# A change to a kernel

A Trainium2 kernel in raw Bass. Each change is traced through the code before it is run; then its result is given, and at the end why.

## The inputs

From the reference program:

~~~python
kernel_name = 'mk_adaln_ffn_d4_seqx_r8_6ba9fa'
~~~

The reference program's inputs, by name, type and shape:

~~~text
x: float32 [64, 32, 128]
cond_8: float32 [64, 8]
L0_cond_weight: float32 [8, 128, 128]
L0_cond_mask: float32 [128, 128]
L0_cond_bias: float32 [128]
L0_ffn_Wg: float32 [8, 128]
L0_ffn_ln_scale: float32 [8, 128]
L0_ffn_ln_bias: float32 [8, 128]
L0_ffn_W1: float32 [8, 128, 32]
L0_ffn_b1: float32 [8, 32]
L0_ffn_W2: float32 [8, 32, 128]
L0_ffn_b2: float32 [8, 128]
L1_cond_skill_gate: float32 [8, 128, 512]
L1_cond_skill_up: float32 [8, 128, 512]
L1_cond_skill_down: float32 [8, 512, 128]
L1_cond_shared_gate: float32 [128, 512]
L1_cond_shared_up: float32 [128, 512]
L1_cond_shared_down: float32 [512, 128]
L1_ffn_gate_w: float32 [128, 32]
L1_ffn_shared_gate_w: float32 [128, 256]
L1_ffn_shared_up_w: float32 [128, 256]
L1_ffn_shared_down_w: float32 [256, 128]
L1_ffn_routed_gate_w: float32 [32, 128, 256]
L1_ffn_routed_up_w: float32 [32, 128, 256]
L1_ffn_routed_down_w: float32 [32, 256, 128]
L2_cond_W_base: float32 [128, 128]
L2_cond_b_base: float32 [128]
L2_cond_As: float32 [8, 16, 128]
L2_cond_Bs: float32 [8, 128, 16]
L2_ffn_weight: float32 [128, 128]
L2_ffn_ln_gamma: float32 [128]
L2_ffn_ln_beta: float32 [128]
L3_cond_W_up: float32 [8, 256, 128]
L3_cond_b_up: float32 [8, 256]
L3_cond_W_gate: float32 [8, 256, 128]
L3_cond_b_gate: float32 [8, 256]
L3_cond_W_down: float32 [8, 128, 256]
L3_cond_b_down: float32 [8, 128]
L3_ffn_k0: bool [256, 512]
L3_ffn_k1: bool [512, 512]
L3_ffn_k2: bool [512, 128]
L3_ffn_s0: float32 []
L3_ffn_s1: float32 []
L3_ffn_s2: float32 []
~~~

## The kernel

This version passes the check below. Parts that the changes do not touch are left out, as marked.

~~~python
from contextlib import ExitStack
import numpy as np
import concourse.bass as bass
from concourse import mybir
F32 = mybir.dt.float32
F32R = mybir.dt.float32r
BF16 = mybir.dt.bfloat16
I32 = mybir.dt.int32
U8 = mybir.dt.uint8
ALU = mybir.AluOpType
ACT = mybir.ActivationFunctionType
AX_X = mybir.AxisListType.X
P = 128
NSEQ, SEQ = 64, 32
NTOK = NSEQ * SEQ
NT = NTOK // P
SPT = P // SEQ
CH = 512
NC = NTOK // CH
TPC = CH // P
E = 8
H0 = 32
I1 = 512
EF, IF = 32, 256
# ... lines 25 to 27 left out
def worst_groups(rows, experts, size):
    return (rows + experts * (size - 1)) // size
G1 = worst_groups(2 * NSEQ, E, SPT)
GF = worst_groups(NTOK, EF, P)
# ... lines 32 to 38 left out
RING = 6
MAGIC = 1.5 * 2.0 ** 23
def f32_constants():
    p = np.arange(P)[:, None]
    q = np.arange(P)[None, :]
    return {
# ... lines 45 to 49 left out
        "place": np.tile(np.arange(SPT * G1)[None, :], (P, 1)),
        "group": np.tile(np.arange(max(G1, GF, G3))[None, :], (P, 1)),
        "steps_seq": np.tile(SPT * np.arange(NSEQ // SPT)[None, :], (P, 1)),
        "rev": np.tile(EF - np.arange(EF)[None, :], (P, 1)),
# ... lines 54 to 58 left out
        "inner": np.tile((np.arange(EF * NT)[None, :] % NT != 0), (P, 1)),
    }
def bf16_constants():
    p = np.arange(P)[:, None]
    q = np.arange(P)[None, :]
    return {
        "ident": (p == q),
        "before": (p < q),
        "ones": np.ones((P, P)),
        "quad": np.concatenate([(q // SEQ == r) & (p >= 0) for r in range(SPT)], 1),
        "pair": np.concatenate([p * (q // SEQ == r) for r in range(SPT)], 1),
        "spread": np.repeat(np.arange(E)[None, :] == p, H0, 1),
    }
def packed(parts, dtype):
    at, where = 0, {}
    for name, a in parts.items():
        where[name] = (at, a.shape[1])
        at += a.shape[1]
    return np.ascontiguousarray(np.concatenate([np.asarray(a, np.float32) for a in parts.values()], 1)).astype(dtype), where
def constants():
    return packed(f32_constants(), np.float32), packed(bf16_constants(), mybir.dt.np(BF16))
class Lane:
    def __init__(self, sem):
        self.sem, self.count, self.todo, self.passed = sem, 0, [], {}
    def do(self, make, *waits):
        self.wait(*waits)
        self.count += 1
        self.todo.append(lambda e: make(e).then_inc(self.sem, 1))
        return (self.sem, self.count)
    def go(self, make, *waits):
        self.wait(*waits)
        self.todo.append(make)
    def wait(self, *waits):
        for w in waits:
            if w is None:
                continue
            if isinstance(w, list):
                self.wait(*w)
                continue
            sem, value = w
            if self.passed.get(id(sem), 0) < value:
                self.passed[id(sem)] = value
                self.todo.append(lambda e, sem=sem, value=value: e.wait_ge(sem, value))
    def last(self):
        return (self.sem, self.count) if self.count else None
    def play(self, e):
        for make in self.todo:
            make(e)
class Arrivals:
    def __init__(self, sem):
        self.sem, self.count = sem, 0
    def dma(self, lane, make, *waits):
        lane.wait(*waits)
        self.count += 16
        lane.todo.append(lambda e: make(e).then_inc(self.sem, 16))
        return (self.sem, self.count)
def bc(ap, n):
    return ap.unsqueeze(2).broadcast_to([ap.shape[0], ap.shape[1], n])
def bm(ap, m):
    return ap.unsqueeze(1).broadcast_to([ap.shape[0], m, ap.shape[1]])
def split(ap, m):
    return ap.rearrange("p (m n) -> p m n", m=m)
def tiles_of(ap):
    return ap.rearrange("(t p) d -> p t d", p=P)
def run(steps):
    last = None
    for last in steps:
        pass
    return last
def last_of(steps):
    last = None
    for last in steps:
        yield
    return last
def interleave(chains, first):
    chains, now = list(zip(chains, first)), 0
    while chains:
        chains = [(c, at) for c, at in chains if now < at or next(c, run) is not run]
        now += 1
class Core:
    pass
def start(nc, ctx, A, out, where32, where16):
    core = Core()
    core.nc, core.ctx, core.A, core.out = nc, ctx, A, out
    core.where32, core.where16 = where32, where16
    core.pe, core.act, core.dve, core.pool, core.sp = (
        Lane(semaphore(core, "done_" + n)) for n in ("pe", "act", "dve", "pool", "sp"))
    core.arrivals = {}
    memory(core)
    return core
def semaphore(core, name):
    return core.ctx.enter_context(core.nc.semaphore(name))
def arrival(core, name):
    if name not in core.arrivals:
        core.arrivals[name] = Arrivals(semaphore(core, "moved_" + name))
    return core.arrivals[name]
def move(core, lane, name, to, of, *waits):
    return arrival(core, name).dma(lane, lambda e: e.dma_start(to, of), *waits)
def gather(core, name, to, of, index, *waits):
    at = bass.IndirectOffsetOnAxis(index, 0)
    return arrival(core, name).dma(core.pool, lambda e: e.indirect_dma_start(to, None, of, at), *waits)
def scatter(core, name, to, index, of, *waits):
    at = bass.IndirectOffsetOnAxis(index, 0)
    return arrival(core, name).dma(core.pool, lambda e: e.indirect_dma_start(to, at, of, None), *waits)
def memory(core):
# ... lines 164 to 166 left out
    core.ctx.enter_context(nc.sbuf_tensor("arena", [P, (nc.sbuf_bytes_remaining - 128) // 4], F32))
    size_of = {F32: 4, F32R: 4, BF16: 2, I32: 4, U8: 1}
    top = [base]
    def put(name, shape, dt=F32, at=top):
        tensor = nc.alloc_sbuf_tensor_at(name, shape, dt, offset=at[0])
        at[0] += -(-int(np.prod(shape[1:])) * size_of[dt] // 32) * 32
        return tensor
    core.cst = put("cst", [P, sum(n for _, n in core.where32.values())])
    core.csb = put("csb", [P, sum(n for _, n in core.where16.values())], BF16)
    core.x_tok = put("x_tok", [P, NT, P])
    core.mix = put("mix", [P, NT, P])
    core.xT = put("xT", [P, NTOK])
    core.small = put("small", [P, 1376])
    core.ints = put("ints", [P, 3 * G1 + 2 * G3 + 2 * NT + GF], I32)
    core.hotb1 = put("hotb1", [P, E], BF16)
    core.hotb3 = put("hotb3", [P, E], BF16)
    core.at1 = put("at1", [P, SPT * G1], BF16)
    core.at3 = put("at3", [P, SPT * G3], BF16)
    core.rows = put("rows", [P, RING, P])
    core.rowsT = put("rowsT", [P, 3, P])
    core.gated = put("gated", [P, 2, I1])
    core.hid = put("hid", [P, 2, I1])
    core.hidT = put("hidT", [P, 2, I1])
    core.compared = put("compared", [P, NT * EF])
    core.hotF = put("hotF", [P, NT * EF], BF16)
    at = [top[0]]
    core.counts, core.running = put("counts", [P, NT * EF], at=at), put("running", [P, NT * EF], at=at)
    core.chosen = put("chosen", [P, 2, 2, CH])
    assert at[0] <= top[0] - 2 * CH * 4
    core.result = put("result", [P, 3, P])
    feed = top[0]
    core.w1f = put("w1f", [P, (EF + 1) * W1F])
    core.late = -(-(top[0] + (E + 1) * W1C * 4 - end) // (W1F * 4))
    mixture = top[0] - core.late * W1F * 4
    top = [mixture]
    core.w1c = put("w1c", [P, (E + 1) * W1C], at=top)
    assert top[0] <= end and core.late > 0
    at = [feed]
    core.l0w = put("l0w", [P, (E + 1) * P], at=at)
    core.maskT = core.l0w[:, E * P:]
    core.cond_all = put("cond_all", [P, E * NSEQ], at=at)
    core.scaled = put("scaled", [P, 2, E, CH], at=at)
    core.l0p = put("l0p", [P, L0P], at=at)
    core.w10, core.w20 = core.l0p[:, 0:E * H0], split(core.l0p[:, E * H0:E * H0 + 2 * P], 2)
    core.lnsT, core.wg0, core.b10, core.l0b = (core.l0p[:, L0P - b:L0P - a] for a, b in (
        (E + 3, 3 * E + 3), (3, E + 3), (1, 3), (0, 1)))
    core.b10s = put("b10s", [P, 2], at=at)
    core.w10s = put("w10s", [P, E * H0], at=at)
    core.w10b = put("w10b", [P, E * H0], at=at)
    core.b20 = put("b20", [E, 3 * P], at=at)
    core.b20p = put("b20p", [E, 3 * P], BF16, at=at)
    core.oh0 = put("oh0", [P, NT * E], BF16, at=at)
    core.ohT = put("ohT", [E, NTOK], BF16, at=at)
    core.h0 = put("h0", [P, 2, 2, CH], at=at)
    core.yT = put("yT", [P, NTOK], at=at)
    core.xhat = put("xhat", [P, NT, P], at=at)
    assert at[0] <= mixture, (at[0], mixture)
    core.bhi = put("bhi", [P, 2, 4 * CH], F32R, at=[mixture])
    core.blo = put("blo", [P, 2, 4 * CH], F32R, at=[mixture + 8 * CH * 4])
    at = [mixture + core.late * W1F * 4]
    core.w3c = put("w3c", [P, E * W3C], at=at)
    core.bias3 = put("bias3", [3, E * W3C], BF16, at=at)
    core.adaT = put("adaT", [P, P], at=at)
    core.wbT = put("wbT", [P, P], at=at)
    core.adbT = put("adbT", [P, P], at=at)
    core.bb2 = put("bb2", [P, P], at=at)
    core.lng2 = put("lng2", [P, 2], at=at)
    core.wraw = put("wraw", [P, P], at=at)
    core.s3 = put("s3", [P, 3], at=at)
    assert at[0] <= end, (at[0], end)
    at = [feed]
    core.wq = put("wq", [P, P], at=at)
    core.b3 = put("b3", [E, B3C], at=at)
    core.b3rest = put("b3rest", [E, 2 * B3C], at=at)
    core.b3p = put("b3p", [E, 3 * B3C], BF16, at=at)
    core.hsT = put("hsT", [P, NC, CH], at=at)
    core.kraw = put("kraw", [P, 2 * F3 + 4 * F3 + 4 * P], U8, at=at)
    core.w3a = put("w3a", [P, F3], F32R, at=at)
    core.w3b = put("w3b", [P, 4 * F3], F32R, at=at)
    core.w3d = put("w3d", [P, 4 * P], F32R, at=at)
    core.uhi = put("uhi", [P, 2, CH], F32R, at=at)
    core.ulo = put("ulo", [P, 2, CH], F32R, at=at)
    core.kf = put("kf", [P, 2 * F3], at=[at[0]])
    core.ahi = put("ahi", [P, 2, 4 * CH], F32R, at=at)
    core.alo = put("alo", [P, 2, 4 * CH], F32R, at=at)
    assert at[0] <= mixture, (at[0], mixture)
    core.bank = [core.ctx.enter_context(nc.psum_tensor(f"bank{i}", [P, CH], F32)) for i in range(8)]
    core.freed = [None] * 8
    core.small_at = core.ints_at = 0
    core.rows_free, core.rowsT_free, core.result_sent = [None] * RING, [None] * 3, [None] * 3
    core.gated_free, core.hid_free, core.hidT_free = [None] * 2, [None] * 2, [None] * 2
    def dram(name, n):
        return nc.dram_tensor(name, [n, P], F32).ap()
    core.x1_rows = dram("x1_rows", NTOK)
    core.mix1_rows = dram("mix1_rows", SPILL1 + P * G1)
    core.sorted_rows = dram("sorted_rows", P * GF)
    core.ffn1_rows = dram("ffn1_rows", P * GF)
    core.x3_rows = dram("x3_rows", NTOK)
    core.mix3_rows = dram("mix3_rows", P * G3)
def c32(core, name, rows=P):
    at, n = core.where32[name]
    return core.cst[0:rows, at:at + n]
def c16(core, name, rows=P):
    at, n = core.where16[name]
    return core.csb[0:rows, at:at + n]
def some(core, n):
    core.small_at += n
    assert core.small_at <= core.small.shape[1], core.small_at
    return core.small[:, core.small_at - n:core.small_at]
def some_ints(core, n):
    core.ints_at += n
    assert core.ints_at <= core.ints.shape[1], core.ints_at
    return core.ints[:, core.ints_at - n:core.ints_at]
def first_loads(core):
    A, sp, act = core.A, core.sp, core.act
    core.got_maps = move(core, act, "l0w", core.l0w[:, :], A["l0w"])
    core.got_xT = [move(core, sp if c % 2 == 0 else act, f"xT_{c}", core.xT[:, c * CH:(c + 1) * CH], A["xT"][:, c * CH:(c + 1) * CH])
                   for c in range(1)]
    core.got_cond_all = move(core, sp, "cond_all", core.cond_all[:, :], A["cond_all"].partition_broadcast(P))
    core.cond2 = some(core, E)
    core.got_cond = [move(core, sp, "cond_a", core.cond2[0:NSEQ, :], A["cond"]),
                     move(core, sp, "cond_b", core.cond2[NSEQ:P, :], A["cond"])]
    core.got0 = move(core, act, "l0p", core.l0p[:, :], A["l0p"])
    core.got_xT += [move(core, sp if c % 2 == 0 else act, f"xT_{c}", core.xT[:, c * CH:(c + 1) * CH], A["xT"][:, c * CH:(c + 1) * CH])
                    for c in range(1, NC)]
    core.got_b20 = move(core, act, "b20", core.b20[:, 0:P], A["b20"])
    core.got_csb = move(core, act, "csb", core.csb[:, :], A["csb"])
    core.got_cst = move(core, sp, "cst", core.cst[:, :], A["cst"])
    core.condT, core.gate_w = some(core, NSEQ), some(core, EF)
    core.got_kept = [move(core, act, "kept", to, of) for to, of in (
        (core.condT[0:E, :], A["condT"]), (core.gate_w, A["gate_w"]))][-1]
    core.got_x = move(core, sp, "x_tok", core.x_tok[:, :, :], tiles_of(A["x"]))
    core.got_w1c = {}
    for e in range(E + 1):
        core.got_w1c[e] = move(core, sp, f"w1c_{e}", core.w1c[:, e * W1C:(e + 1) * W1C], A["w1c"][e])
    core.halves = some(core, NT)
    core.have_halves = core.pool.do(lambda e: e.memset(core.halves, -0.5))
    zero = core.pool.do(lambda e: e.memset(core.rows[:, 0, :], 0.0))
    core.zeroed = move(core, sp, "zeroed", tiles_of(core.sorted_rows), bm(core.rows[:, 0, :], GF), zero)
    core.rows_free[0] = core.zeroed
# ... lines 307 to 330 left out
def bf16_parts(core, x, parts, rest, *waits):
    dve, n = core.dve, x.shape[-1]
    s = dve.do(lambda e: e.tensor_copy(parts[:, 0:n], x), *waits)
    s = dve.do(lambda e: e.tensor_tensor(rest[:, 0:n], x, parts[:, 0:n], ALU.subtract), s)
    s = dve.do(lambda e: e.tensor_copy(parts[:, n:2 * n], rest[:, 0:n]), s)
    s = dve.do(lambda e: e.tensor_tensor(rest[:, n:2 * n], rest[:, 0:n], parts[:, n:2 * n], ALU.subtract), s)
    return dve.do(lambda e: e.tensor_copy(parts[:, 2 * n:3 * n], rest[:, n:2 * n]), s)
def products(core, make, n, *waits):
    core.pe.wait(*waits)
    for i in range(n - 1):
        core.pe.go(lambda e, i=i: make(e, i))
    return core.pe.do(lambda e: make(e, n - 1))
def transposes(core, k, of, *waits):
    return products(core, lambda e, t: e.transpose(core.bank[k][:, t * P:(t + 1) * P], of(t), c32(core, "ident")),
                    TPC, *waits)
# ... lines 346 to 373 left out
    core.wpair, core.hpair, core.hfirst = some(core, 1), some(core, E), some(core, E)
# ... lines 375 to 379 left out
    core.have_pairs = dve.do(lambda e: e.tensor_scalar(core.hfirst, hot1, first, None, ALU.mult))
def route(core, hot, hotb, at, groups, columns, weights, absent):
# ... lines 382 to 385 left out
    m = products(core, lambda e, i: e.matmul(b[:, i * E:(i + 1) * E], c16(core, ("before", "ones")[i]), hotb[:, :],
                                              start=True, stop=True), 2, s, core.got_csb, core.freed[k])
    n = core.where32["steps_seq"][1]
    below = core.chosen[:, 0, 0, 0:E * n]
    ngroups, upto, place = some(core, E), some(core, E), some(core, 1)
    start, pos = some(core, E), some(core, E)
    s = dve.do(lambda e: e.tensor_tensor(split(below, E), bc(b[:, E:2 * E], n), bm(c32(core, "steps_seq"), E), ALU.is_gt), m)
    s = dve.do(lambda e: e.tensor_reduce(ngroups, split(below, E), AX_X, ALU.add), s)
    s = dve.do(lambda e: e.tensor_tensor_scan(upto, c32(core, "ones")[:, 0:E], ngroups, 0.0, ALU.mult, ALU.add), s)
    s = dve.do(lambda e: e.tensor_tensor(start, upto, ngroups, ALU.subtract), s)
    s = core.freed[k] = dve.do(lambda e: e.scalar_tensor_tensor(pos, start, float(SPT), b[:, 0:E], ALU.mult, ALU.add), s)
    yield
    s = dve.do(lambda e: e.tensor_tensor(pos, pos, hot, ALU.mult), s)
    s = dve.do(lambda e: e.tensor_reduce(place, pos, AX_X, ALU.add), s)
    if absent:
        s = dve.do(lambda e: e.tensor_tensor(place, place, c32(core, "absent"), ALU.add), s)
    have_place = s
    yield
    s = dve.do(lambda e: e.tensor_scalar(at[:, :], c32(core, "place")[:, 0:SPT * groups], place, None, ALU.is_equal), s)
    at4 = at[:, :].rearrange("p (g r) -> p r g", r=SPT)
    m = products(core, lambda e, i: e.matmul(
        b[:, 64 * (i // SPT):64 * (i // SPT) + groups],
        c16(core, ("pair", "quad")[i // SPT])[:, i % SPT * P:(i % SPT + 1) * P], at4[:, i % SPT, :],
        start=i % SPT == 0, stop=i % SPT == SPT - 1), 2 * SPT, s, core.freed[k])
    pair, filled, high = some(core, groups), some(core, groups), some(core, groups)
    src, first = some_ints(core, groups), some_ints(core, groups)
    s = dve.do(lambda e: e.tensor_copy(pair, b[:, 0:groups]), m)
    f = core.freed[k] = dve.do(lambda e: e.tensor_copy(filled, b[:, 64:64 + groups]))
    s = dve.do(lambda e: e.tensor_scalar(high, pair, float(NSEQ), -float(NSEQ), ALU.is_ge, ALU.mult), s)
    s = dve.do(lambda e: e.tensor_tensor(high, high, pair, ALU.add), s)
    have_src = dve.do(lambda e: e.tensor_scalar(src, high, float(SEQ), c32(core, "within"), ALU.mult, ALU.add), s)
    dst = scale = have_dst = None
    yield
    if weights is not None:
        dst, scale = some_ints(core, groups), some(core, groups)
        spill = c32(core, "spill")
        s = dve.do(lambda e: e.tensor_scalar(pair, pair, float(SEQ), c32(core, "within"), ALU.mult, ALU.add), have_src)
        s = dve.do(lambda e: e.tensor_tensor(pair, pair, spill, ALU.subtract), s)
        s = dve.do(lambda e: e.tensor_tensor(pair, pair, filled, ALU.mult), s, f)
        have_dst = dve.do(lambda e: e.tensor_tensor(dst, pair, spill, ALU.add), s)
        yield
        wquad, atf = core.chosen[:, 1, 0, :], core.chosen[:, 1, 1, 0:SPT * groups]
        dve.do(lambda e: e.tensor_scalar(wquad, c32(core, "quad"), weights, None, ALU.mult))
        s = dve.do(lambda e: e.tensor_copy(atf, at[:, :]))
        yield
        f4 = atf.rearrange("p (g r) -> p r g", r=SPT)
        m = products(core, lambda e, r: e.matmul(b[:, 0:groups], wquad[:, r * P:(r + 1) * P], f4[:, r, :],
                                                  start=r == 0, stop=r == SPT - 1), SPT, s, core.freed[k])
        core.freed[k] = dve.do(lambda e: e.tensor_copy(scale, b[:, 0:groups]), m)
        have_dst = [have_dst, core.freed[k]]
        yield
    past, expert = core.chosen[:, 0, 1, 0:groups * E], some(core, groups)
    s = dve.do(lambda e: e.tensor_tensor(split(past, groups), bm(upto, groups), bc(c32(core, "group")[:, 0:groups], E), ALU.is_le),
               have_place)
    s = dve.do(lambda e: e.tensor_reduce(expert, split(past, groups), AX_X, ALU.add), s)
    s = dve.do(lambda e: e.tensor_scalar(expert, expert, float(E - 1), float(columns), ALU.min, ALU.mult), s)
    s = dve.do(lambda e: e.tensor_copy(first, expert), s)
    return dict(src=src, dst=dst, scale=scale, first=first, place=place, have_src=have_src,
                have_dst=have_dst, have_first=s, have_place=have_place)
def route_mixtures(core):
    yield from choose(core)
    core.route1 = yield from route(core, core.hpair, core.hotb1, core.at1, G1, W1C, core.wpair, False)
    core.route3 = yield from route(core, core.hfirst, core.hotb3, core.at3, G3, W3C, None, True)
    wplace = core.chosen[:, 0, 0, :]
    s = core.dve.do(lambda e: e.tensor_scalar(wplace, c32(core, "quad"), core.route3["place"], None, ALU.mult),
                    core.route3["have_place"], core.pe.last())
    yield
    m = products(core, lambda e, r: e.matmul(core.bank[7][:, 0:NT], wplace[:, r * P:(r + 1) * P],
                                              c32(core, "pick")[:, r * NT:(r + 1) * NT], start=r == 0, stop=r == SPT - 1),
                     SPT, s, core.freed[7])
    core.back3 = some_ints(core, NT)
    core.have_back3 = core.freed[7] = core.dve.do(lambda e: e.tensor_scalar(
        core.back3, core.bank[7][:, 0:NT], float(SEQ), c32(core, "within"), ALU.mult, ALU.add), m)
    core.routed = core.have_back3
def layer0(core, routing, following):
    pe, act, dve, pool = core.pe, core.act, core.dve, core.pool
    yT, bank, freed = core.yT, core.bank, core.freed
    ident, nseq = c32(core, "ident"), CH // SEQ
    scaled_free, h0_free, gated_free = [None] * 2, [None] * 2, core.gated_free
    stats, best = some(core, 6 * NT), some(core, NT)
    spread = core.where16["spread"][0]
    core.have_x1 = [None] * NC
    ready = {}
    def first_matrices():
        have_w10s = pool.do(lambda e: e.tensor_tensor(split(core.w10s[:, :], E), split(core.w10, E), bc(core.lnsT[:, 0:E], H0), ALU.mult), core.got0)
        s = pool.do(lambda e: e.tensor_tensor(split(core.w10b[:, :], E), split(core.w10, E), bc(core.lnsT[:, E:2 * E], H0), ALU.mult))
        m = products(core, lambda e, h: e.matmul(bank[6][:, h:h + 1], core.w10b[:, h * P:(h + 1) * P], c32(core, "ones")[:, 0:1],
                                                 start=True, stop=True), 2, s, core.got_cst, freed[6])
        freed[6] = dve.do(lambda e: e.tensor_tensor(core.b10s[:, :], core.b10, bank[6][:, 0:2], ALU.add), m, core.got0)
        ready["first"] = [have_w10s, freed[6]]
        ready["b20"] = bf16_parts(core, core.b20[:, 0:P], core.b20p, core.b20[:, P:3 * P], core.got_b20)
    have_yT = []
    have_scaled = {}
    def scalings():
        for c in range(NC):
            for g in range(E):
                if c == 0:
                    w = core.l0w[:, g * P:(g + 1) * P]
                    dve.do(lambda e, w=w: e.tensor_tensor(w, w, core.maskT, ALU.mult), core.got_maps)
                have_scaled[c, g] = dve.do(lambda e, g=g, c=c: e.tensor_tensor(
                    split(core.scaled[:, c % 2, g, :], nseq), split(core.xT[:, c * CH:(c + 1) * CH], nseq),
                    bc(core.cond_all[:, g * NSEQ + c * nseq:g * NSEQ + (c + 1) * nseq], SEQ), ALU.mult),
                    core.got_xT[c], core.got_cond_all, scaled_free[c % 2])
                if g % 2:
                    yield
    def maps():
        for c in range(NC):
            k = 4 * (c % 2)
            for g in range(E):
                m = products(core, lambda e, _, g=g, c=c, k=k: e.matmul(
                    bank[k][:, :], core.l0w[:, g * P:(g + 1) * P], core.scaled[:, c % 2, g, :], start=g == 0, stop=g == E - 1),
                    1, have_scaled[c, g], freed[k])
                if g < E - 1 and g % 2:
                    yield
            scaled_free[c % 2] = m
            freed[k] = act.do(lambda e, c=c, k=k: e.activation(yT[:, c * CH:(c + 1) * CH], bank[k][:, :], ACT.Identity, bias=core.l0b[:, 0:1], scale=1.0), m, core.got0)
            have_yT.append(freed[k])
            yield
    def chunk(c):
        i = c % 2
        b0, b1, b2, b3 = (4 * i + k for k in range(4))
        cols = slice(c * CH, (c + 1) * CH)
        tiles = range(c * TPC, (c + 1) * TPC)
        if c == 0:
            first_matrices()
        have_lg = products(core, lambda e, t: e.matmul(bank[b2][:, t * E:(t + 1) * E], yT[:, tiles[t] * P:(tiles[t] + 1) * P], core.wg0,
                                                       start=True, stop=True), TPC, have_yT[c], core.got0, freed[b2])
        m = transposes(core, b1, lambda t: yT[:, tiles[t] * P:(tiles[t] + 1) * P], have_yT[c], core.got_cst, freed[b1])
        for t in range(TPC):
            dve.do(lambda e, t=t: e.bn_stats(stats[:, 6 * tiles[t]:6 * tiles[t] + 6], bank[b1][:, t * P:(t + 1) * P]), m)
        ok, minus, rstd = mean_rstd(core, stats[:, 6 * c * TPC:6 * (c + 1) * TPC], TPC, 1e-5, dve.last())
        oh0 = core.oh0[:, c * TPC * E:(c + 1) * TPC * E]
        tmp = some(core, TPC * E)
        hot = run(first_max(core, split(bank[b2][:, 0:TPC * E], TPC), TPC, E, best[:, c * TPC:(c + 1) * TPC], split(tmp, TPC), split(oh0, TPC), have_lg))
        freed[b2] = hot
        for t in range(TPC):
            s = dve.do(lambda e, t=t: e.tensor_scalar(
                core.xhat[:, tiles[t], :], bank[b1][:, t * P:(t + 1) * P], minus[:, t:t + 1], rstd[:, t:t + 1], ALU.add, ALU.mult), ok)
        freed[b1] = s
        yield
        half = bank[b2][0:E, 0:CH // 2].bitcast(BF16)
        m = products(core, lambda e, t: e.transpose(half[:, t * P:(t + 1) * P], oh0[:, t * E:(t + 1) * E], c16(core, "ident")),
                     TPC, hot, core.got_csb, freed[b2])
        have_ohT = freed[b2] = act.do(lambda e: e.activation(core.ohT[:, cols], half, ACT.Copy), m)
        m = transposes(core, b3, lambda t: core.xhat[:, tiles[t], :], s, freed[b3])
        have_xhT = freed[b3] = act.do(lambda e: e.activation(core.xT[:, cols], bank[b3][:, :], ACT.Copy), m)
        yield
        for h, k, k2 in ((0, b0, b2), (1, b3, b1)):
            m = products(core, lambda e, _, h=h, k=k: e.matmul(bank[k][:, :], core.w10s[:, h * P:(h + 1) * P], core.xT[:, cols],
                                                               start=True, stop=True), 1, have_xhT, ready["first"], freed[k])
            m2 = products(core, lambda e, _, h=h, k2=k2: e.matmul(
                bank[k2][:, :], core.csb[0:E, spread + h * P:spread + (h + 1) * P], core.ohT[:, cols],
                start=True, stop=True), 1, have_ohT, freed[k2])
            freed[k] = act.do(lambda e, h=h, k=k: e.activation(
                core.gated[:, h, :], bank[k][:, :], ACT.Gelu, bias=core.b10s[:, h:h + 1], scale=1.0), m, ready["first"], gated_free[h])
            have_h = freed[k2] = gated_free[h] = dve.do(lambda e, h=h, k2=k2: e.tensor_tensor(
                core.h0[:, i, h, :], core.gated[:, h, :], bank[k2][:, :], ALU.mult), freed[k], m2, h0_free[i])
        yield
        def product(e, n):
            t, n = divmod(n, 5)
            j = tiles[t]
            to = bank[b1][:, t * P:(t + 1) * P]
            if n < 2:
                return e.matmul(to, core.h0[:, i, n, t * P:(t + 1) * P], core.w20[:, n, :], start=n == 0, stop=False)
            return e.matmul(to, core.ohT[:, j * P:(j + 1) * P], core.b20p[:, (n - 2) * P:(n - 1) * P], start=False, stop=n == 4)
        m = h0_free[i] = products(core, product, 5 * TPC, have_h, ready["b20"], freed[b1])
        rows = core.x_tok[:, c * TPC:(c + 1) * TPC, :]
        s = core.have_x1[c] = freed[b1] = dve.do(lambda e: e.tensor_tensor(rows, rows, split(bank[b1][:, :], TPC), ALU.add), m, core.got_x)
        core.kept_x1 = move(core, core.sp, "x1_rows", tiles_of(core.x1_rows)[:, c * TPC:(c + 1) * TPC, :], rows, s)
    per = E // 2
    last = 2 + per * NC
    interleave([scalings(), maps(), routing, *(chunk(c) for c in range(NC)), following],
               first=[0, 2, 1, *(2 + per * (c + 1) for c in range(NC)), last])
def experts(core, n, item):
    pe, act, dve, bank, freed = core.pe, core.act, core.dve, core.bank, core.freed
    items, state = [], [dict() for _ in range(n)]
    rowsT_free, gated_free, hid_free, hidT_free = core.rowsT_free, core.gated_free, core.hid_free, core.hidT_free
    def turn(i):
        items.append(item(i))
        it, s = items[i], state[i]
        if "turned" in it:
            return
        rows, have = it["rows"]
        m = products(core, lambda e, _: e.transpose(bank[6][:, 0:P], rows, c32(core, "ident")), 1, have, core.freed[6])
        if "slot" in it:
            core.rows_free[it["slot"]] = m
        s["xT"] = core.rowsT[:, i % 3, :]
        s["have_xT"] = freed[6] = dve.do(lambda e: e.tensor_copy(s["xT"], bank[6][:, 0:P]), m, rowsT_free[i % 3])
    def first_products(i):
        it, s = items[i], state[i]
        if "turned" in it:
            s["xT"], s["have_xT"] = it["turned"]()
        width, bias = it["width"], it.get("bias")
        g = i % 2
        u, up_at = (g + 2, 0) if width == I1 else (g, width)
        reg = s["first"] = {}
        if not isinstance(it["first"], int):
            column, have = it["first"]
            pe.wait(have)
            pe.go(lambda e: reg.setdefault("v", e.value_load(column, min_val=0, max_val=it["most"])))
        else:
            reg["v"] = it["first"]
        pe.wait(it.get("have_w"), s["have_xT"], freed[g], freed[u])
        if width == I1:
            pe.go(lambda e: e.matmul(bank[g][:, :], s["xT"], it["w"][:, bass.ds(reg["v"], CH)], start=True, stop=True))
            s["gu"] = pe.do(lambda e: e.matmul(bank[u][:, :], s["xT"], it["w"][:, bass.ds(reg["v"] + CH, CH)], start=True, stop=True))
        else:
            if bias is not None:
                pe.go(lambda e: e.matmul(bank[g][:, :], c16(core, "ones")[0:3, :], bias[:, bass.ds(reg["v"], CH)], start=True, stop=False))
            s["gu"] = pe.do(lambda e: e.matmul(bank[g][:, :], s["xT"], it["w"][:, bass.ds(reg["v"], CH)], start=bias is None, stop=True))
        if "turned" not in it:
            rowsT_free[i % 3] = s["gu"]
        a = act.do(lambda e: e.activation(core.gated[:, i % 2, 0:width], bank[g][:, 0:width], it["func"]), s["gu"], gated_free[i % 2])
        d = dve.do(lambda e: e.tensor_tensor(core.hid[:, i % 2, 0:width], core.gated[:, i % 2, 0:width],
                                             bank[u][:, up_at:up_at + width], ALU.mult), a, hid_free[i % 2])
        gated_free[i % 2] = freed[u] = s["have_hid"] = d
        if g != u:
            freed[g] = a
    def turn_hidden(i):
        s, k, width = state[i], 4 + i % 2, items[i]["width"]
        m = products(core, lambda e, b: e.transpose(bank[k][:, b * P:(b + 1) * P], core.hid[:, i % 2, b * P:(b + 1) * P], c32(core, "ident")),
                     width // P, s["have_hid"], core.freed[k])
        hid_free[i % 2] = m
        s["have_hidT"] = freed[k] = act.do(lambda e: e.activation(core.hidT[:, i % 2, 0:width], bank[k][:, 0:width], ACT.Copy), m, hidT_free[i % 2])
    def second_products(i):
        it, s = items[i], state[i]
        v, width, bias = s["first"], it["width"], it.get("bias")
        to = bank[7][:, 0:P]
        pe.wait(s["have_hidT"], freed[7])
        if bias is not None:
            pe.go(lambda e: e.matmul(to, c16(core, "ones")[0:3, :], bias[:, bass.ds(v["v"] + 2 * width, P)], start=True, stop=False))
        for b in range(width // P):
            s["y"] = pe.do(lambda e, b=b: e.matmul(to, core.hidT[:, i % 2, b * P:(b + 1) * P],
                                                   it["w"][:, bass.ds(v["v"] + 2 * width + b * P, P)],
                                                   start=b == 0 and bias is None, stop=b == width // P - 1))
        hidT_free[i % 2] = s["y"]
        freed[7] = it["sink"](to, s["y"])
    turn(0)
    turn(1)
    for i in range(n + 2):
        if i + 2 < n:
            turn(i + 2)
        if i < n:
            first_products(i)
        if 0 <= i - 2 < n:
            second_products(i - 2)
        if 0 <= i - 1 < n:
            turn_hidden(i - 1)
        yield i
def gathered(core, source, route, g, *waits):
    slot = g % RING
    have = gather(core, f"rows_{slot}", core.rows[:, slot, :], source, route["src"][:, g:g + 1],
                       route["have_src"], core.rows_free[slot], *waits)
    return core.rows[:, slot, :], have
def layer1(core):
    pe, act, dve = core.pe, core.act, core.dve
    core.got_w1f, core.have_mixT, have_mix, fetched = [], [None] * NC, [None] * NT, {}
    ahead = NT // 2
    ffn = NT + G1
    groups = ffn + NT
    def mixture_item(i):
        if ahead <= i < ahead + G1:
            g, r = i - ahead, core.route1
            def send(y, m):
                slot = g % 3
                s = dve.do(lambda e: e.tensor_scalar(core.result[:, slot, :], y, r["scale"][:, g:g + 1], None, ALU.mult),
                           m, core.result_sent[slot], r["have_dst"])
                core.result_sent[slot] = scatter(core, f"scattered_{slot}", core.mix1_rows, r["dst"][:, g:g + 1], core.result[:, slot, :], s)
                return s
            return dict(width=I1, func=ACT.Gelu_apprx_tanh, rows=fetched[g], first=(r["first"][0:1, g:g + 1], r["have_first"]), most=(E - 1) * W1C, w=core.w1c[:, W1C:],
                        have_w=[core.got_w1c[e] for e in range(1, E + 1)], sink=send, slot=g % RING)
        j = i if i < ahead else i - G1
        def keep(y, m):
            have_mix[j] = dve.do(lambda e: e.tensor_copy(core.mix[:, j, :], y), m)
            return have_mix[j]
        return dict(width=I1, func=ACT.Gelu_apprx_tanh, rows=(core.x_tok[:, j, :], core.have_x1[j // TPC]), first=0, w=core.w1c, have_w=core.got_w1c[0], sink=keep)
    def ffn_item(i):
        if i < NT:
            def add(y, m):
                return dve.do(lambda e: e.tensor_tensor(core.x_tok[:, i, :], core.x_tok[:, i, :], y, ALU.add), m, core.kept_x1)
            return dict(width=IF, func=ACT.Silu, turned=lambda: (core.xT[:, i * P:(i + 1) * P], core.have_mixT[i // TPC]), first=0, w=core.w1f,
                        have_w=core.got_w1f[0], sink=add)
        g = i - NT
        def send(y, m):
            slot = g % 3
            s = dve.do(lambda e: e.tensor_copy(core.result[:, slot, :], y), m, core.result_sent[slot])
            core.result_sent[slot] = move(core, core.sp, f"sent_{slot}", core.ffn1_rows[g * P:(g + 1) * P], core.result[:, slot, :], s)
            return s
        return dict(width=IF, func=ACT.Silu, rows=fetched[g], first=(core.firstF[0:1, g:g + 1], core.have_firstF), most=(EF - 1) * W1F,
                    w=core.w1f[:, W1F:], have_w=core.got_routed, sink=send, slot=g % RING)
    chosen_free = {}
    def load(c):
        return [move(core, core.sp, f"chosen_{k}_{c % 2}", split(core.chosen[:, c % 2, k, :], TPC),
                     tiles_of(core.mix1_rows[k * NTOK + c * CH:k * NTOK + (c + 1) * CH]), chosen_free.get(c % 2, core.routed), core.result_sent)
                for k in range(2)]
    def add(c, got):
        part = core.mix[:, c * TPC:(c + 1) * TPC, :]
        s = dve.do(lambda e: e.tensor_tensor(part, part, split(core.chosen[:, c % 2, 0, :], TPC), ALU.add), got, have_mix[c * TPC:(c + 1) * TPC])
        chosen_free[c % 2] = dve.do(lambda e: e.tensor_tensor(part, part, split(core.chosen[:, c % 2, 1, :], TPC), ALU.add), s)
        return chosen_free[c % 2]
    def turn(c, s):
        k = 4 + c % 2
        m = transposes(core, k, lambda t: core.mix[:, c * TPC + t, :], s, core.freed[k])
        core.have_mixT[c] = core.freed[k] = act.do(lambda e: e.activation(core.xT[:, c * CH:(c + 1) * CH], core.bank[k][:, :], ACT.Copy), m)
    core.bestF = some(core, NT)
    def choose_experts(c):
        tiles, cols = slice(c * TPC, (c + 1) * TPC), slice(c * TPC * EF, (c + 1) * TPC * EF)
        have_lg = products(core, lambda e, t: e.matmul(
            core.bank[6][:, t * EF:(t + 1) * EF], core.xT[:, (c * TPC + t) * P:(c * TPC + t + 1) * P], core.gate_w, start=True, stop=True),
            TPC, core.have_mixT[c], core.got_kept, core.freed[6])
        core.have_hotF = core.freed[6] = run(first_max(
            core, split(core.bank[6][:, 0:TPC * EF], TPC), TPC, EF, core.bestF[:, tiles], split(core.compared[:, cols], TPC),
            split(core.hotF[:, cols], TPC), have_lg))
    def sum_chunk(c):
        s = add(c, loaded[c])
        if c + 2 < NC:
            loaded[c + 2] = load(c + 2)
        yield
        turn(c, s)
        yield
        choose_experts(c)
    begins = {ahead + G1 + 4: 0, ahead + G1 + 5: 1, ahead + G1 + 7: 2, ffn + 1: 3}
    loaded, summing, routing = {}, [], route_tokens(core)
    for i in experts(core, groups + GF, lambda i: mixture_item(i) if i < ffn else ffn_item(i - ffn)):
        if i == ahead - 4:
            core.layer0_done = [pe.last(), dve.last(), act.last()]
        g = i - (ahead - 4)
        for coming in range(RING - 3) if g == 0 else [g + RING - 4] if g > 0 else []:
            if coming < G1:
                fetched[coming] = gathered(core, core.x1_rows, core.route1, coming, core.kept_x1)
        if 0 <= g < EF + 1 - core.late:
            core.got_w1f.append(move(core, core.sp, "w1f" if g else "w1f_shared", core.w1f[:, g * W1F:(g + 1) * W1F], core.A["w1f"][g], core.layer0_done))
        if i == ahead + G1 + 2:
            loaded = {0: load(0), 1: load(1)}
        if i in begins:
            summing.append(sum_chunk(begins[i]))
        for chain in summing:
            next(chain, None)
        if i == ffn + 1:
            core.mixture_done = [pe.last(), dve.last(), act.last()]
            layer1_weights(core)
        if i == ffn + 3:
            core.mix_turned, core.counts_free = pe.last(), list(chosen_free.values())
        if i > ffn + 3:
            for _ in range(12):
                next(routing, None)
        g = i - (groups - RING)
        if g == 0:
            run(routing)
        if 0 <= g < GF:
            slot = g % RING
            have = move(core, core.sp, f"sorted_{slot}", core.rows[:, slot, :], core.sorted_rows[g * P:(g + 1) * P], core.sorts, core.rows_free[slot])
            fetched[g] = (core.rows[:, slot, :], have)
        if i == groups:
            core.xT_free = pe.last()
        yield
    core.ffn1_sent = list(core.result_sent)
def layer1_weights(core):
    A, done = core.A, core.mixture_done
    for i in range(EF + 1 - core.late, EF + 1):
        late = move(core, core.sp, "late", core.w1f[:, i * W1F:(i + 1) * W1F], A["w1f"][i], done)
    core.got_routed = [core.got_w1f[-1], late]
    core.got2 = [move(core, core.sp, "w2", to, of, done) for to, of in (
        (core.adaT[:, :], A["adaT"]), (core.wbT[:, :], A["wbT"]), (core.adbT[:, :], A["adbT"]),
        (core.bb2[:, :], A["bb2"].partition_broadcast(P)), (core.lng2[:, :], A["lng2"]), (core.wraw[:, :], A["wraw"]))][-1]
    core.got_s3 = [move(core, core.sp, "s3", core.s3[:, i:i + 1], A[f"s{i}"].partition_broadcast(P), done) for i in range(3)][-1]
    for i in range(E):
        core.got_w3c = move(core, core.sp, "w3c", core.w3c[:, i * W3C:(i + 1) * W3C], A["w3c"][i], done)
def route_tokens(core):
    dve, bank = core.dve, core.bank
    tmp, hotb, hot = core.compared, core.hotF, core.have_hotF
    score = some(core, NT)
    core.sorts = [None] * 4
    have_score = core.act.do(lambda e: e.activation(score, core.bestF, ACT.Sigmoid), hot)
    before = products(core, lambda e, i: e.matmul(bank[3][:, :], c16(core, "before"), hotb[:, :], start=True, stop=True), 1, hot, core.freed[3])
    total = products(core, lambda e, i: e.matmul(bank[2][:, :], c16(core, "ones"), hotb[:, :], start=True, stop=True), 1, core.freed[2])
    tot, cum = core.counts, core.running
    s = core.freed[2] = dve.do(lambda e: e.tensor_copy(split(tot[:, :], EF).rearrange("p e j -> p j e"), split(bank[2][:, :], NT)),
                               total, core.counts_free)
    s = dve.do(lambda e: e.tensor_tensor_scan(cum[:, :], c32(core, "inner"), tot[:, :], 0.0, ALU.mult, ALU.add), s)
    yield
    counts = split(cum[:, :], EF)[:, :, NT - 1]
    ngroups, upto, start = some(core, EF), some(core, EF), some(core, EF)
    b = dve.do(lambda e: e.tensor_tensor(tot[:, :], cum[:, :], tot[:, :], ALU.subtract), s)
    a = dve.do(lambda e: e.tensor_scalar(ngroups, counts, 1.0 / P, (P - 1) / P - 0.498, ALU.mult, ALU.add), s)
    a = dve.do(lambda e: e.tensor_scalar(ngroups, ngroups, MAGIC, None, ALU.add), a)
    a = dve.do(lambda e: e.tensor_scalar(ngroups, ngroups, MAGIC, None, ALU.subtract), a)
    a = dve.do(lambda e: e.tensor_tensor_scan(upto, c32(core, "ones")[:, 0:EF], ngroups, 0.0, ALU.mult, ALU.add), a)
    a = dve.do(lambda e: e.tensor_tensor(start, upto, ngroups, ALU.subtract), a)
    yield
    a = dve.do(lambda e: e.scalar_tensor_tensor(split(tot[:, :], EF), bc(start, NT), float(P), split(tot[:, :], EF), ALU.mult, ALU.add), a, b)
    yield
    a = dve.do(lambda e: e.tensor_tensor(split(cum[:, :], NT), split(tot[:, :], EF).rearrange("p e j -> p j e"), split(bank[3][:, :], NT), ALU.add), a, before)
    core.freed[3] = a
    yield
    a = dve.do(lambda e: e.tensor_tensor(cum[:, :], cum[:, :], hotb[:, :], ALU.mult), a)
    place, core.placeF = some(core, NT), some_ints(core, NT)
    a = dve.do(lambda e: e.tensor_reduce(place, split(cum[:, :], NT), AX_X, ALU.add), a)
    a = core.have_placeF = dve.do(lambda e: e.tensor_copy(core.placeF, place), a)
    for c in range(NC):
        part = core.mix[:, c * TPC:(c + 1) * TPC, :]
        have_rows = dve.do(lambda e, c=c, part=part: e.tensor_tensor(part, part, bc(score[:, c * TPC:(c + 1) * TPC], P), ALU.mult), have_score, core.mix_turned)
        for j in range(c * TPC, (c + 1) * TPC):
            core.sorts[j % 4] = scatter(core, f"sort_{j % 4}", core.sorted_rows, core.placeF[:, j:j + 1], core.mix[:, j, :], a, have_rows, core.zeroed)
    yield
    core.firstF = some_ints(core, GF)
    expert = some(core, GF)
    at = 0
    while at < GF:
        m = min(NT, GF - at)
        past = tmp[:, 0:m * EF]
        a = dve.do(lambda e, at=at, m=m, past=past: e.tensor_tensor(
            split(past, m), bm(upto, m), bc(c32(core, "group")[:, at:at + m], EF), ALU.is_le), a)
        a = dve.do(lambda e, at=at, m=m, past=past: e.tensor_reduce(expert[:, at:at + m], split(past, m), AX_X, ALU.add), a)
        at += m
        yield
    a = dve.do(lambda e: e.tensor_scalar(expert, expert, float(EF - 1), float(W1F), ALU.min, ALU.mult), a)
    core.have_firstF = dve.do(lambda e: e.tensor_copy(core.firstF, expert), a)
def layer2(core):
    A, pe, act, dve, bank, freed = core.A, core.pe, core.act, core.dve, core.bank, core.freed
    done = [pe.last(), dve.last(), act.last()]
    core.got_k = [move(core, core.sp, "k", core.kraw[:, at:at + n], A[name], done) for name, at, n in (
        ("k0", 0, 2 * F3), ("k1", 2 * F3, 4 * F3), ("k2", 6 * F3, 4 * P))][-1]
    got_b3 = move(core, core.sp, "b3", core.b3[:, :], A["b3"], done)
    s = bf16_parts(core, core.b3[:, :], core.b3p, core.b3rest, got_b3)
    for part in range(3):
        for i in range(E):
            core.have_bias3 = move(core, core.sp, "bias3", core.bias3[part:part + 1, i * W3C:i * W3C + B3C],
                                        core.b3p[i:i + 1, part * B3C:(part + 1) * B3C], s, core.dve.last())
    wx, absw, beta, inv = some(core, NSEQ), some(core, 1), some(core, 1), some(core, 1)
    m = products(core, lambda e, i: e.matmul(bank[7][:, 0:NSEQ], c32(core, "rank_up", E), core.condT[0:E, :],
                                              start=True, stop=True), 1, core.got_kept, core.freed[7])
    s = freed[7] = dve.do(lambda e: e.tensor_scalar(wx, bank[7][:, 0:NSEQ], 2.0, None, ALU.mult), m)
    have_wx = s
    s = dve.do(lambda e: e.tensor_reduce(absw, core.wraw[:, :], AX_X, ALU.add, apply_absolute_value=True), core.got2)
    m = products(core, lambda e, i: e.matmul(bank[7][:, 0:1], c32(core, "ones"), absw, start=True, stop=True), 1, s, core.freed[7])
    have_beta = freed[7] = dve.do(lambda e: e.tensor_scalar(beta, bank[7][:, 0:1], 1.0 / (P * P), None, ALU.mult), m)
    s = dve.do(lambda e: e.tensor_scalar(inv, beta, 1e-5, None, ALU.add), have_beta)
    s = dve.do(lambda e: e.reciprocal(inv, inv), s)
    s = dve.do(lambda e: e.tensor_scalar(core.wq[:, :], core.wraw[:, :], inv, MAGIC, ALU.mult, ALU.add), s)
    s = dve.do(lambda e: e.tensor_scalar(core.wq[:, :], core.wq[:, :], MAGIC, -1.0, ALU.subtract, ALU.max), s)
    have_wq = dve.do(lambda e: e.tensor_scalar(core.wq[:, :], core.wq[:, :], 1.0, None, ALU.min), s)
    y = [(core.gated, core.hid)[c % 2][:, c // 2, :] for c in range(NC)]
    peak = some(core, NC)
    core.have_x2 = []
    xnT = core.mix[:, :, :].rearrange("p a b -> p (a b)")
    have_xn = []
    stats = some(core, 6 * NT)
    have_rows = [None] * NC
    def bring(c):
        have_rows[c] = [gather(core, f"back_{c * TPC + t}", y[c][:, t * P:(t + 1) * P], core.ffn1_rows,
                               core.placeF[:, c * TPC + t:c * TPC + t + 1], core.ffn1_sent, done, core.have_placeF)
                        for t in range(TPC)]
    def chunk(c):
        b0, b1, nseq = 2 * c, 2 * c + 1, CH // SEQ
        tiles, cols = range(c * TPC, (c + 1) * TPC), slice(c * CH, (c + 1) * CH)
        rows = core.x_tok[:, c * TPC:(c + 1) * TPC, :]
        s = dve.do(lambda e: e.tensor_tensor(rows, rows, split(y[c], TPC), ALU.add), have_rows[c])
        yield
        m = transposes(core, b0, lambda t: core.x_tok[:, tiles[t], :], s, freed[b0])
        yield
        have_xT = freed[b0] = act.do(lambda e: e.activation(core.xT[:, cols], bank[b0][:, :], ACT.Copy), m, core.xT_free)
        yield
        m = products(core, lambda e, _: e.matmul(bank[b1][:, :], core.adaT[:, :], core.xT[:, cols], start=True, stop=True), 1, have_xT, core.got2, freed[b1])
        yield
        have_hs = freed[b1] = dve.do(lambda e: e.tensor_tensor(
            split(core.hsT[:, c, :], nseq), split(bank[b1][:, :], nseq), bc(wx[:, c * nseq:(c + 1) * nseq], SEQ), ALU.mult), m, have_wx)
        yield
        def product(e, n):
            t, n = divmod(n, 2)
            to = bank[b0][:, t * P:(t + 1) * P]
            if n == 0:
                return e.matmul(to, core.xT[:, tiles[t] * P:(tiles[t] + 1) * P], core.wbT[:, :], start=True, stop=False)
            return e.matmul(to, core.hsT[:, c, t * P:(t + 1) * P], core.adbT[:, :], start=False, stop=True)
        m = products(core, product, 2 * TPC, have_hs, freed[b0])
        yield
        s = freed[b0] = dve.do(lambda e: e.tensor_tensor(
            split(y[c], TPC), split(bank[b0][:, :], TPC), bm(core.bb2[:, :], TPC), ALU.add), m)
        for t in range(TPC):
            dve.do(lambda e, t=t: e.bn_stats(stats[:, 6 * tiles[t]:6 * tiles[t] + 6], y[c][:, t * P:(t + 1) * P]), s)
        ok, minus, rstd = mean_rstd(core, stats[:, 6 * c * TPC:6 * (c + 1) * TPC], TPC, 1e-3, dve.last())
        yield
        yield
        for t in range(TPC):
            tile = y[c][:, t * P:(t + 1) * P]
            s = dve.do(lambda e, t=t, tile=tile: e.tensor_scalar(tile, tile, minus[:, t:t + 1], rstd[:, t:t + 1], ALU.add, ALU.mult), ok)
        yield
        m = transposes(core, b1, lambda t: y[c][:, t * P:(t + 1) * P], s, freed[b1])
        yield
        s = freed[b1] = act.do(lambda e: e.activation(
            xnT[:, cols], bank[b1][:, :], ACT.Identity, bias=core.lng2[:, 1:2], scale=core.lng2[:, 0:1]), m, core.sorts)
        yield
        have_xn.append(dve.do(lambda e: e.tensor_reduce(peak[:, c:c + 1], xnT[:, cols], AX_X, ALU.max, apply_absolute_value=True), s))
    for c in range(NC):
        bring(c)
    interleave([chunk(c) for c in range(NC)], first=[2 * c for c in range(NC)])
    core.xT_free = pe.last()
    top, topr, gmax, ginv, back = some(core, 1), some(core, 1), some(core, 1), some(core, 1), some(core, 1)
    s = dve.do(lambda e: e.tensor_reduce(top, peak, AX_X, ALU.max), have_xn)
# ... lines 885 to 892 left out
    def quantised(c):
# ... lines 894 to 903 left out
        core.kept_x3 = move(core, core.sp, "x3_rows", tiles_of(core.x3_rows)[:, c * TPC:(c + 1) * TPC, :], rows, s)
    interleave([quantised(c) for c in range(NC)], first=range(NC))
    core.mix_free = pe.last()
def signs(core):
    dve, kf, s3 = core.dve, core.kf, core.s3
    sign, twice, minus, size = (some(core, 2) for _ in range(4))
    core.last_scale = some(core, 1)
# ... lines 911 to 926 left out
    core.have_signs = dve.do(lambda e: e.tensor_scalar(core.w3d[:, :], core.kraw[:, 6 * F3:], 2.0, -1.0, ALU.mult, ALU.add))
# ... lines 928 to 930 left out
    def item(g):
        def send(y, m):
            slot = g % 3
            s = core.dve.do(lambda e: e.tensor_copy(core.result[:, slot, :], y), m, core.result_sent[slot])
            core.result_sent[slot] = move(core, core.sp, f"sent_{slot}", core.mix3_rows[g * P:(g + 1) * P], core.result[:, slot, :], s)
            return s
        return dict(width=I3, func=ACT.Silu, bias=core.bias3, rows=fetched[g], first=(r["first"][0:1, g:g + 1], r["have_first"]), most=(E - 1) * W3C, w=core.w3c,
                    have_w=[core.got_w3c, core.have_bias3], sink=send, slot=g % RING)
    def fetch(g):
        if g < G3:
            fetched[g] = gathered(core, core.x3_rows, r, g, core.kept_x3)
# ... lines 942 to 948 left out
def layer3_ffn(core):
# ... lines 950 to 953 left out
    def next_bank():
        used[0] += 1
        return used[0] % 6
    u_free = [None] * 2
    done = [pe.last(), dve.last(), act.last()]
    have_u = [None] * NC
    have_a = [[None] * 4 for _ in range(NC)]
    have_b = [[None] * 4 for _ in range(NC)]
    a_free, b_free = [done] * 2, [done] * 2
    bhi, blo = core.bhi, core.blo
    def halves_of(to_hi, to_lo, k, m, *waits):
        s = act.do(lambda e: e.activation(to_hi, bank[k][:, :], ACT.Relu), m, *waits)
        freed[k] = dve.do(lambda e: e.scalar_tensor_tensor(to_lo, bank[k][:, :], 0.0, to_hi.bitcast(F32), ALU.max, ALU.subtract), s)
        return freed[k]
    def input_(c):
        k = next_bank()
        m = transposes(core, k, lambda t: u[:, c * TPC + t, :], got[c * TPC:(c + 1) * TPC], core.freed[k])
        h = act.do(lambda e: e.activation(core.uhi[:, c % 2, :], bank[k][:, :], ACT.Copy), m, u_free[c % 2])
        have_u[c] = freed[k] = dve.do(lambda e: e.tensor_tensor(core.ulo[:, c % 2, :], bank[k][:, :], core.uhi[:, c % 2, :].bitcast(F32), ALU.subtract), h)
    def first(c, f):
        k = next_bank()
        m = products(core, lambda e, i: e.matmul(
            bank[k][:, :], core.w3a[:, f * P:(f + 1) * P], (core.uhi, core.ulo)[i][:, c % 2, :], start=i == 0, stop=i == 1),
            2, have_u[c], core.have_signs, core.freed[k])
        at = slice(f * CH, (f + 1) * CH)
        have_a[c][f] = halves_of(core.ahi[:, c % 2, at], core.alo[:, c % 2, at], k, m, a_free[c % 2])
        u_free[c % 2] = m
    def second(c, f):
        k = next_bank()
        def product(e, i):
            b, half = divmod(i, 2)
            return e.matmul(bank[k][:, :], core.w3b[:, b * F3 + f * P:b * F3 + (f + 1) * P],
                            (core.ahi, core.alo)[half][:, c % 2, b * CH:(b + 1) * CH], start=i == 0, stop=i == 7)
# ... lines 987 to 993 left out
        def product(e, i):
            t, n = divmod(i, 8)
            b, half = divmod(n, 2)
            return e.matmul(bank[k][:, t * P:(t + 1) * P], (bhi, blo)[half][:, c % 2, b * CH + t * P:b * CH + (t + 1) * P],
                            core.w3d[:, b * P:(b + 1) * P], start=n == 0, stop=n == 7)
# ... lines 999 to 1003 left out
    for f in range(4):
        first(0, f)
    for c in range(NC):
        if c + 1 < NC:
            input_(c + 1)
        for f in range(4):
            second(c, f)
            for g in ((0, 1), (2,), (3,), ())[f]:
                if c + 1 < NC:
                    first(c + 1, g)
        if c:
            third(c - 1)
    third(NC - 1)
    core.sp.wait(core.stored)
def build(nc, A, out, where32, where16):
# ... lines 1019 to 1032 left out
    def get(n):
        return np.asarray(x[n])
    def side(blocks):
        a = blocks.reshape(*blocks.shape[:-2], -1, P, blocks.shape[-1])
        return np.moveaxis(a, -3, -2).reshape(*blocks.shape[:-2], P, -1)
    def turned(a):
        return np.swapaxes(a, -1, -2)
# ... lines 1040 to 1070 left out
def kernel(**inputs):
# ... lines 1072 to 1075 left out
    A = {n: nc.dram_tensor(f"in_{n}", a.shape, mybir.dt.from_np(a.dtype), kind="ExternalInput").ap()
         for n, a in arrays.items()}
    out = nc.dram_tensor("out_x", (NTOK, P), F32, kind="ExternalOutput").ap()
# ... lines 1079 to 1082 left out
~~~

## The check

Each version is built for the chip and then run in the instruction-level simulator with its race detector on. The run must end, and the outputs must be finite and agree with the reference within bounds. A version can fail by a data race, a semaphore race, a deadlock, NaN or inf, wrong values, a read of memory that it has not written, or a refusal by the build. The simulator fills memory that was never written with NaN and refuses most reads of bytes that still belong to an earlier tile.

## Change 1, to the kernel above

~~~diff
--- before.py
+++ after.py
@@ -523,6 +523,7 @@
                 core.xhat[:, tiles[t], :], bank[b1][:, t * P:(t + 1) * P], minus[:, t:t + 1], rstd[:, t:t + 1], ALU.add, ALU.mult), ok)
         freed[b1] = s
         yield
+        yield
         half = bank[b2][0:E, 0:CH // 2].bitcast(BF16)
         m = products(core, lambda e, t: e.transpose(half[:, t * P:(t + 1) * P], oh0[:, t * E:(t + 1) * E], c16(core, "ident")),
                      TPC, hot, core.got_csb, freed[b2])
@@ -708,6 +709,7 @@
     loaded, summing, routing = {}, [], route_tokens(core)
     for i in experts(core, groups + GF, lambda i: mixture_item(i) if i < ffn else ffn_item(i - ffn)):
         if i == ahead - 4:
+            assert None not in core.have_x1
             core.layer0_done = [pe.last(), dve.last(), act.last()]
         g = i - (ahead - 4)
         for coming in range(RING - 3) if g == 0 else [g + RING - 4] if g > 0 else []:
@@ -727,7 +729,7 @@
         if i == ffn + 3:
             core.mix_turned, core.counts_free = pe.last(), list(chosen_free.values())
         if i > ffn + 3:
-            for _ in range(12):
+            for _ in range(4):
                 next(routing, None)
         g = i - (groups - RING)
         if g == 0:
~~~

### Trace

1. Hunks in order.
   - Hunk 1: an empty segment in `chunk(c)` between the layer-norm part and the transposes. It shifts the issue of banks b0..b3, `ohT`, `xT`, `gated`, `h0`, `x_tok` and `have_x1` by one round.
   - Hunk 2: a Python assert on `core.have_x1` at `i == ahead - 4`.
   - Hunk 3: `range(12)` becomes `range(4)` for `next(routing, None)`. It spreads `route_tokens` (banks 2 and 3, `counts`, `running`, `mix`, `sorted_rows`, `firstF`) over more iterations.

2. Rounds for hunk 1. NTOK = 2048, NC = 4, TPC = 4, NT = 16, per = 4, last = 18. `interleave` advances every started chain once per round, in list order. Chunk c starts at 6 + 4c. Call its working segments S0 (statistics, xhat), S1 (transposes), S2 (hidden), S3 (output). Before: chunk 0 at 6, 7, 8, 9. After: S0 at 6, nothing at 7, S1 8, S2 9, S3 10. Chunk 1: 10, 12, 13, 14. Chunk 2: 14, 16, 17, 18. Chunk 3: 18, 20, 21, 22.

3. Does a later segment enter a bank held open by another chain? `maps` accumulates in `k = 4 * (c % 2)` over four rounds: c=0 in rounds 2-5 (bank 0), c=1 in 6-9 (bank 4), c=2 in 10-13 (bank 0), c=3 in 14-17 (bank 4). `freed[k]` is set only at the end, so a foreign matmul inside that window would break the group. Chunk 0 touches b0 = bank 0 only in S2, now round 9, one round before `maps` opens bank 0. Its S3 in round 10 uses bank 1. Chunk 1 uses bank 4 in S2 at round 13; `maps` reopens it at 14, and S3 at 14 uses bank 5. Chunk 2's S2 at 17 uses bank 0 while `maps` is on 4. Chunk 3's S2 at 21 follows all maps. No overlap, with no slack left.

4. Other holders: each chunk segment ends with the `freed` entry of every bank it wrote (`freed[b2] = hot`, `freed[b1] = s`, and so on). The printed parts of `route` also read the bank and set `core.freed[k]` before each yield. `choose` is left out, but chunk 0 uses only banks 0-3, and chunk 1's S0 still comes at round 10. `h0_free[0]` for chunk 2's S2 (round 17) was set at round 10. `gated_free` is one shared list, updated in the segment that writes `gated`, so the experts that start at 18 wait on the right reader.

5. Can reordering close a cycle of waits? Every token is made when its instruction is appended, and each wait names an already appended instruction. All dependencies therefore point backwards in build order.

6. Hunk 2 and the tightest point. Taking `following` as `layer1` itself (its call in `build` is left out), iteration i runs in round 18 + i, and i = 4 is round 22. Chunk 3's S3 is also round 22. Is `core.have_x1[3]` still None there? The list places `*(chunk(c)...)` before `following`, and the comprehension keeps order, so S3 runs first. The assert holds, and `layer0_done` includes S3's PE and DVE work before `w1f` overwrites the feed area. In the same iteration `gathered(..., core.kept_x1)` reads the token of chunk 3: `x1_rows` count 64, the full sum of four DMAs. The Trainium skill's DMA page says that only the full increment shows the data landed; 64 is that.

7. Could an early item carry a None token? Turns 0 to 7 use `have_x1[j // TPC]` for chunks 0 and 1, set at rounds 10 and 14, before 18. Tiles 8-15 come after the G1 = 38 routed groups. Closed.

8. Hunk 3. GF = 6112 // 128 = 47, so the last loop of `route_tokens` takes 16, 16, 15: three yields. With five before it, nine `next` calls finish the generator. Now ffn+4 runs parts 1-4, ffn+5 parts 5-8, ffn+6 part 9.

9. Is bank 3 left open across an iteration? Part 1 writes `before` into bank 3; part 4 reads `split(bank[3][:, :], NT)` and sets `core.freed[3] = a`. Both fall in ffn+4. The FFN items have width 256, hence banks 0/1, 4/5, 6 and 7 anyway.

10. Are the results ready for use? `core.sorts` is filled in part 5 (ffn+5); the row fetch begins at groups - 6 = ffn+10, where `run(routing)` meets an exhausted generator harmlessly. `firstF` exists from ffn+6; the first routed item is made at turn ffn+16, in iteration ffn+14. The late scaling of `mix` still waits on `core.mix_turned`, and `counts_free` covers the `chosen` overlay, whose loads were all issued before.

11. `some` totals are unchanged; only offsets may trade places. The riskiest new access is the gather from `x1_rows` in round 22, closed by `interleave([..., *(chunk(c) for c in range(NC)), following]` keeping the chunk ahead. No fault was found; a pass is the forecast.

Verdict before the run: it passes the check (chance of passing: 95 in 100).

### Result

The version passed the check.

## Why change 1 passed

A near version produced NaN or inf:

~~~text
NonfiniteError: x1_rows has 12288 nan elements, 75% of the runs that the gather moves
~~~

From that version to this one:

~~~diff
--- before.py
+++ after.py
@@ -555,5 +555,5 @@
         core.kept_x1 = move(core, core.sp, "x1_rows", tiles_of(core.x1_rows)[:, c * TPC:(c + 1) * TPC, :], rows, s)
     per = E // 2
-    last = 17
+    last = 2 + per * NC
     interleave([scalings(), maps(), routing, *(chunk(c) for c in range(NC)), following],
                first=[0, 2, 1, *(2 + per * (c + 1) for c in range(NC)), last])
@@ -710,4 +710,5 @@
     for i in experts(core, groups + GF, lambda i: mixture_item(i) if i < ffn else ffn_item(i - ffn)):
         if i == ahead - 4:
+            assert None not in core.have_x1
             core.layer0_done = [pe.last(), dve.last(), act.last()]
         g = i - (ahead - 4)
~~~

The tight place is `layer1` iteration 4 (`ahead - 4`, with `ahead` = 8). It issues the first gathers from `x1_rows` and hands them `core.kept_x1`, whatever token that name holds at that moment. Nothing computes the token from the number of chunks.

With the extra `yield`, chunk 3 starts at round 18 and stores its rows in its last segment, at round 22. With `last = 2 + per * NC` = 18, iteration 4 also falls in round 22. The chunks stand before `following` in the `interleave` list, so the fourth store is already recorded and the token is 64.

The near version has `last = 17`. Iteration 4 then falls in round 21, where the token is chunk 2's, 48, and chunk 3's store is not yet recorded. The gather waits too little. The message's 12288 elements are 96 rows of 128, three sequences of 32 out of a group of four; likely those lie in chunk 3, though the message does not name the rows. In that version `assert None not in core.have_x1` would have stopped the build (not run).

The rule comes from the code: of the DMAs on its own semaphore, a wait covers only those counted into the token when it is taken.

On a chip. No chip run of this version is shown, and a pass in the simulator leaves that open.

The trace in hindsight. The forecast was right. Step 6 decided it: it placed iteration 4 and chunk 3's store both in round 22, used the list order to put the store first, and named the gather's token as 64. The near run shows that one round earlier fails. One clause is false: step 4 says that chunk 0 uses only banks 0-3, but `first_matrices`, which chunk 0 calls in S0, also writes bank 6. It does no harm here, since S0 stays at round 6 and sets `freed[6]` in the same segment. Recounted: starts 6, 10, 14, 18; G1 = 38; GF = 47; nine `next` calls, ending at `ffn+6`. Step 6 took `following` to be `layer1` from a left-out call, and the near message agrees. Step 4 could not see which banks `choose` uses; the pass settles that doubt for the simulator only.

To carry over. When a change adds a step to one of several interleaved generators, recount the round in which its last store is recorded against the round in which a later chain picks up that store's token, including list order within a round.
